# A change to a kernel

A Trainium2 kernel in raw Bass. Each change is traced through the code before it is run; then its result is given, and at the end why.

## The inputs

The reference program's inputs, by name, type and shape:

~~~text
L0_attn_x: float32 [2, 1024, 512]
L0_attn_Wq: float32 [512, 512]
L0_attn_bq: float32 [512]
L0_attn_Wk: float32 [512, 512]
L0_attn_bk: float32 [512]
L0_attn_Wv: float32 [512, 512]
L0_attn_bv: float32 [512]
L0_attn_Wo: float32 [512, 512]
L0_attn_bo: float32 [512]
L0_ffn_gate_w: float32 [1408, 512]
L0_ffn_up_w: float32 [1408, 512]
L0_ffn_down_w: float32 [512, 1408]
L0_ffn_gate_s: float32 [1408]
L0_ffn_up_s: float32 [1408]
L0_ffn_down_s: float32 [512]
~~~

## The kernel

This version passes the check below. Parts that the changes do not touch are left out, as marked.

~~~python
from contextlib import ExitStack
import concourse.bass as bass
from concourse import mybir
ALU = mybir.AluOpType
ACT = mybir.ActivationFunctionType
AX_X = mybir.AxisListType.X
F32 = mybir.dt.float32
F32R = mybir.dt.float32r
BF16 = mybir.dt.bfloat16
I32 = mybir.dt.int32
P = 128
NB, S, H = 2, 1024, 512
NH, D = 16, 32
INTER = 1408
KC = H // P
IT = INTER // P
CH = 512
CC = S // CH
TJ = CH // P
KT = S // P
HEADS = NB * NH
HALF = P // (D // 2)
VW = 2 * D
SCALE = float(1.0 / (D ** 0.5))
# ... lines 25 to 27 left out
SLOTS = 4
K_DOT = 3 * D
# ... lines 30 to 33 left out
for qt in range(KT):
# ... lines 35 to 46 left out
ST_PIECES = [(0, 0, 512, 0), (0, 512, 512, 512), (1, 128, 384, 128), (1, 512, 512, 512),
             (2, 256, 384, 256), (2, 640, 384, 640), (7, 768, 256, 896), (3, 384, 384, 384), (3, 768, 256, 768),
             (6, 768, 256, 768), (4, 512, 512, 512), (5, 640, 384, 640)]
NPC = len(ST_PIECES)
NS = NPC - 1
assert len(S_BANKS) == NPC
EARLY_QK = (0, 0, 1, 1, 1, 1, 1, 1)
EARLY_V = (2, 4, 5, 6)
EARLY = [(0, i) for i in range(NPC) if i != M_ENTRY] + [(1, i) for i in range(NPC)]
assert sum(EARLY_QK + EARLY_V) == len(EARLY)
def s_before(entry):
    return entry - (entry > M_ENTRY)
P_STRIDE = S + P
P_SIZE = KT // 2 * P_STRIDE
P_OFF = [kt * P_STRIDE if 2 * kt < KT else (KT - kt) * S for kt in range(KT)]
P_LOW = max(i for i, piece in enumerate(ST_PIECES) if 2 * piece[0] < KT)
PAIRS = HEADS // 2
GROUPS = HEADS // 4
PV_AFTER = ((3, 9), (3, 9))
TEST_AFTER = (4, 4)
PV_GROUPS = [
    (0, [[("vl", 0)], [("vl", 1)], [("vl", 2)], [("vl", 3)]]),
    (1, [[("v", 0), ("w", 4)], [("v", 1), ("l", None)], [("v", 2), ("l", 4)], [("v", 3), ("l", 5)], [("w", 5)]]),
# ... lines 70 to 89 stand in the diff
W_COLS = H // 2
WARM = 9
LATE_STATS = 4
FFN_PIECE = 3 * FFN_COLS // HEADS
assert IT * H == FFN_COLS
def transformer_block(nc, x, wq, wk, wv, wo, bqk, bv, bo, ffn, gs, us, ds, cos, sin, shift_rows, out):
    ctx = ExitStack()
    with ctx:
        def sb(name, shape, dt, scope=ctx):
            return scope.enter_context(nc.sbuf_tensor(name, shape, dt))
        def sem(name):
            return ctx.enter_context(nc.semaphore(name))
        scratch = nc.dram_tensor("qk_scratch", [2, HEADS, D // 2, 6, S], F32, kind="Internal").ap()
        shift_copy = nc.dram_tensor("shift_copy", [1 + K_ALL - K_DOT, SLOTS * S], F32, kind="Internal").ap()
        ffn_copy = nc.dram_tensor("ffn_copy", [P, 3 * FFN_COLS], F32, kind="Internal").ap()
        rec_rows = nc.dram_tensor("rec_rows", [GROUPS, 4, S], F32, kind="Internal").ap()
# ... lines 106 to 108 left out
        moments = sb("moments", [P, 2 * NB * CC * TJ, 2], F32)
        std = sb("std", [P, TJ], F32)
        rstd = sb("rstd", [P, 2 * NB * CC * TJ], F32)
# ... lines 112 to 119 left out
        row_max = sb("row_max", [P, 2, KT, 2], F32)
        max8 = sb("max8", [P, KT], F32)
        neg_T = sb("neg_T", [LO_AT + KT, 2, P], F32R)
        neg_hi_T, neg_lo_T = neg_T[0:KT, :, :], neg_T[LO_AT:LO_AT + KT, :, :]
        l_cols = sb("l_cols", [P, 4, KT], F32)
        sb("to_256", [P, 8], F32)
        with ExitStack() as under_xT:
            masked = sb("masked", [P, 2, 512], BF16, under_xT)
            o_raw = sb("o_raw", [P, 2, S + 2 * QW], F32, under_xT)
            flag_st = sb("flag_st", [P, FFN_PIECE], F32, under_xT)
        with ExitStack() as xT_scope:
            xT_hi = sb("xT_hi", [P, KC, CH], F32R, xT_scope)
            xT_lo = sb("xT_lo", [P, KC, CH], F32R, xT_scope)
        sb("under_xT_rest", [P, 2 * KC * CH + 64], F32)
        with ExitStack() as under_wo_st:
            w_st = sb("w_st", [P, 2, KC, W_COLS], F32, under_wo_st)
# ... lines 136 to 143 stand in the diff
            xr = sb("xr", [P, CC, TJ, H], F32, after_v)
        with ExitStack() as stage_c2:
            silu = sb("silu", [P, 2, CH], F32, stage_c2)
            hid = sb("hid", [P, 2, CH], F32, stage_c2)
            hid_hi = sb("hid_hi", [P, 3, CH], F32R, stage_c2)
            hid_lo = sb("hid_lo", [P, 3, CH], F32R, stage_c2)
            y_sb = sb("y_sb", [P, TJ, H], F32, stage_c2)
        v_sb = sb("v_sb", [P, NB, KT, H], F32)
        with ExitStack() as before_q:
            xU_hi = sb("xU_hi", [P, KC, CH], F32R, before_q)
            xU_lo = sb("xU_lo", [P, KC, CH], F32R, before_q)
        with ExitStack() as after_q:
            wo_hi = sb("wo_hi", [P, KC, H], F32R, after_q)
            wo_lo = sb("wo_lo", [P, KC, H], F32R, after_q)
        q_st = sb("q_st", [P, SLOTS, S], F32R)
        with ExitStack() as after_two_k:
            wo_st = sb("wo_st", [P, KC, H], F32, after_two_k)
        with ExitStack() as after_k:
            x2_0 = sb("x2_0", [P, KT, H], F32, after_k)
        k_st = sb("k_st", [P, SLOTS, S], F32R)
        with ExitStack() as under_slots:
            xn = sb("xn", [P, TJ, H], F32, under_slots)
        with ExitStack() as after_slots:
            bo_sb = sb("bo_sb", [P, H], F32, after_slots)
            ds_sb = sb("ds_sb", [P, H], F32, after_slots)
        v_slot = sb("v_slot", [P, SLOTS, KT, VW], F32)
        with ExitStack() as under_p:
            w_split = [[sb(f"w_{part}{m}", [P, KC, H], F32R, under_p) for part in ("hi", "lo")] for m in range(3)]
# ... lines 172 to 174 left out
            x_st = sb("x_st", [P, TJ, H], F32, under_p)
            cos_sb = sb("cos_sb", [P, S], F32, under_p)
            sin_sb = sb("sin_sb", [P, S], F32, under_p)
            ecos = sb("ecos", [P, 2, CH], F32, under_p)
            osin = sb("osin", [P, 2, CH], F32, under_p)
        with ExitStack() as after_p:
            wg_sb = sb("wg_sb", [P, KC, INTER], F32R, after_p)
            wu_sb = sb("wu_sb", [P, KC, INTER], F32R, after_p)
            wd_sb = sb("wd_sb", [P, IT, H], F32R, after_p)
            rec_last = sb("rec_last", [P, S], F32, after_p)
        p32 = sb("p32", [P, SLOTS * P_SIZE], F32)
# ... lines 186 to 191 left out
        with ExitStack() as after_o:
            x2_1 = sb("x2_1", [P, KT, H], F32, after_o)
        o_T = sb("o_T", [P, GROUPS, S], F32)
# ... lines 195 to 213 left out
        ln_stats = sem("ln_stats")
        ln_moments = sem("ln_moments")
        ln_std = sem("ln_std")
        ln_rstd = sem("ln_rstd")
        ln_done = sem("ln_done")
        x2_tokens = sem("x2_tokens")
        t_ps = sem("t_ps")
        t_hi = sem("t_hi")
        t_lo = sem("t_lo")
        qk_ps = sem("qk_ps")
        eo_ready = sem("eo_ready")
        rope_done = sem("rope_done")
        rot_hi = sem("rot_hi")
        rot_lo = sem("rot_lo")
        scr_out = [sem(f"scr_out{k}") for k in range(2)]
# ... lines 229 to 235 stand in the diff
        q_rows = sem("q_rows")
        k_rows = sem("k_rows")
        row_max_init = sem("row_max_init")
        head_in = [sem(f"head_in{k}") for k in range(SLOTS)]
        s_ps = sem("s_ps")
        s_max = sem("s_max")
        max_ready = sem("max_ready")
        max_T_ps = sem("max_T_ps")
        max_hi = sem("max_hi")
        max_T = sem("max_T")
        max_in = [sem(f"max_in{k}") for k in range(SLOTS)]
        st_ps = sem("st_ps")
        exp_done = sem("exp_done")
        p_low_masked = sem("p_low_masked")
        p_high_masked = sem("p_high_masked")
        p_sum_step = sem("p_sum_step")
        p_summed = sem("p_summed")
        p_sum_read = sem("p_sum_read")
        pv_part = [sem(f"pv_part{k}") for k in range(PARTS)]
        o_evac = sem("o_evac")
        o_moved = [sem(f"o_moved{k}") for k in range(2)]
# ... lines 257 to 259 left out
        o_joined = sem("o_joined")
        o_scaled = sem("o_scaled")
        wo_in = sem("wo_in")
# ... lines 263 to 270 left out
        xr_in = [sem(f"xr_in{k}") for k in range(NB * CC)]
# ... lines 272 to 287 left out
        N_CH = NB * CC
        block = ctx.enter_context(nc.Block())
        def stage_a_done(eng):
            eng.wait_ge(v_ready, N_CH * TJ)
# ... lines 292 to 297 left out
        def chunks(eng):
            with eng.Fori(0, NB) as b:
                for cc in range(CC):
                    yield b, cc, b * CC + cc
# ... lines 302 to 307 left out
        def o_bank(u, part):
            return (O_BANK, ST_BANK + 2, ST_BANK)[part] if u == PAIRS - 1 else O_BANK
        def rec_of(g):
            if g == GROUPS - 1:
                return rec_last[:, :]
            return o_T[:, GROUPS - 1, :] if g < GROUPS - 2 else k_st[:, (HEADS - 2) % SLOTS, :].bitcast(F32)
# ... lines 314 to 317 left out
        def x2_tile(c, j):
            b, cc = divmod(c, CC)
            return (x2_0, x2_1)[b][:, cc * TJ + j, :]
        @block.sync
        def _(sp):
            def load_x(dst, c):
                b, cc = divmod(c, CC)
# ... lines 325 to 327 left out
            for n in range(6):
                if n >= 2:
                    sp.wait_ge(w_lo_done, n - 1)
                src = (wq, wk, wv)[n // 2].rearrange("p (k h) -> p k h", h=H)[:, :, n % 2 * W_COLS:(n % 2 + 1) * W_COLS]
# ... lines 332 to 345 left out
            def load_late():
                sp.wait_ge(w_lo_done, 4)
                sp.wait_ge(v_lo_done, 2)
                sp.dma_start(bv_sb[:, :], bv.partition_broadcast(P)).then_inc(bv_in, 16)
                sp.wait_ge(shift_copied, 16)
                sp.dma_start(k_st[K_DOT:K_ALL, :, :].rearrange("p t s -> p (t s)").bitcast(F32), shift_copy[1:, :]).then_inc(k_rows, 16)
            for c in range(N_CH):
                b, cc = divmod(c, CC)
                if c == N_CH - 1:
                    sp.wait_ge(v_ps, TJ * c)
                    for k in range(2):
                        sp.wait_ge(scr_out[k], 48 * 2 * CC)
                    for t in range(SLOTS):
                        load_head(t, t)
                    sp.dma_start(q_st[K_DOT + 2:K_ALL, :, :].rearrange("p t s -> p (t s)").bitcast(F32), shift_copy[0:1, :]).then_inc(q_rows, 16)
                for p in range(4):
                    if p == 3 and c + 2 < N_CH:
                        sp.wait_ge(ln_done, c + 3)
                        load_x(x_st[:, :, :], c + 2).then_inc(x_in, 16)
                    heads = scratch[p // 2, b * NH + p % 2 * HALF:b * NH + (p % 2 + 1) * HALF, :, :, cc * CH:(cc + 1) * CH].rearrange("h i r s -> (h i) r s")
                    sp.wait_ge(rot_hi, 4 * c + p + 1)
                    for r in HI_ROWS[p // 2]:
                        sp.dma_start(heads[:, r:r + 2, :], st_hi[:, p % 2, :, :].bitcast(F32)).then_inc(scr_out[p % 2], 16)
                    sp.wait_ge(rot_lo, 4 * c + p + 1)
                    r = LO_ROWS[p // 2]
                    sp.dma_start(heads[:, r:r + 2, :], st_lo[:, p % 2, :, :].bitcast(F32)).then_inc(scr_out[p % 2], 16)
                if c == 0:
                    load_late()
            def load_max(u):
                sp.wait_ge(max_T, u + 1)
# ... lines 376 to 394 stand in the diff
                for a in range(2):
                    row = VW * a + D
                    sp.dma_start(l_cols[:, 2 + a, :], o_raw[row:row + 1, u % 2, 0:S].rearrange("o (p e) -> o p e", e=KT)).then_inc(o_moved[u % 2], 16)
                for a in range(2):
                    sp.dma_start(o_T[(2 + a) * D:(3 + a) * D, GROUPS - 1, :], o_raw[VW * a:VW * a + D, u % 2, 0:S]).then_inc(o_moved[u % 2], 16)
            def store_rec(g):
                sp.wait_ge(l_rec, g + 1)
                sp.dma_start(rec_rows[g].rearrange("h (p e) -> p h e", e=KT), l_cols[:, :, :]).then_inc(l_out, 16)
            def load_rec(g):
                sp.wait_ge(l_out, 16 * (g + 1))
                if g > 0:
                    sp.wait_ge(o_scaled, g)
                if g == GROUPS - 2:
                    sp.wait_ge(st_ps, NPC * (HEADS - 1))
# ... lines 409 to 425 stand in the diff
                else:
# ... lines 427 to 432 stand in the diff
                    sp.dma_start(ds_sb[:, :], ds.partition_broadcast(P)).then_inc(c_in, 16)
                    sp.wait_ge(v_copied, HEADS)
                    load_x(xr[:, 0, :, :], 0).then_inc(xr_in[0], 16)
                if t % 4 == 3 and t >= 7:
                    load_rec((t - 7) // 4)
                if t + SLOTS == NH:
                    for k in range(2):
                        sp.wait_ge(scr_out[k], 48 * 2 * N_CH)
                if t + SLOTS < HEADS:
                    sp.wait_ge(st_ps, NPC * (t + 1))
                    load_head(t + SLOTS, t % SLOTS)
            load_max(0)
            for t in range(HEADS):
                b_step(t)
            move_pair(PAIRS - 2)
            sp.wait_ge(pv_part[2], part_done(2, PAIRS))
            move_last_pair()
            store_rec(GROUPS - 1)
            load_rec(GROUPS - 1)
            load_x(xr[:, 1, :, :], 1).then_inc(xr_in[1], 16)
            sp.wait_ge(ffn_copied, 16 * HEADS)
# ... lines 454 to 456 left out
            for k in range(CC):
                sp.wait_ge(x2_ready, TJ * (k + 1))
                load_x(xr[:, k, :, :], CC + k).then_inc(xr_in[CC + k], 16)
# ... lines 460 to 464 left out
                    sp.dma_start(out[bass.ds(b, 1), cc * CH + j * P:cc * CH + (j + 1) * P, :].rearrange("o p h -> (o p) h"), y_sb[:, j, :]).then_inc(y_out[j], 16)
            for j in range(TJ):
                sp.wait_ge(y_out[j], 16 * N_CH)
        @block.gpsimd
        def _(pool):
            pool.memset(ident[:, :], 0.0)
            pool.memset(mask_qk[:, :], 0.0)
            pool.memset(eps[:, :], LN_EPS).then_inc(consts, 1)
            pool.wait_ge(consts, 1)
            pool.affine_select(out=ident[:, :], in_=ident[:, :], compare_op=ALU.not_equal, fill=1.0, base=0,
                               pattern=[[-1, P]], channel_multiplier=1)
            pool.affine_select(out=mask_qk[:, :], in_=mask_qk[:, :], compare_op=ALU.is_ge, fill=NEG, base=512 - P,
                               pattern=[[-1, 512]], channel_multiplier=1).then_inc(consts, 1)
            pool.wait_ge(const_in, 80)
            def value_weight_lo(n):
# ... lines 480 to 491 stand in the diff
                    pool.wait_ge(eo_ready, n + 1)
                    if n >= 2:
                        pool.wait_ge(rot_lo, n - 1)
                    pool.tensor_tensor(rot[:, p % 2, 0, :], ecos[:, p % 2, :], osin[:, p % 2, :], ALU.subtract)
# ... lines 496 to 522 stand in the diff
                base = t % SLOTS * P_SIZE
                low = p32[:, base:base + P_SIZE].rearrange("p (j w) -> p j w", w=P_STRIDE)[:, :, 0:P]
                pool.wait_ge(exp_done, NPC * t + P_LOW + 1)
                pool.affine_select(out=low, in_=low, compare_op=ALU.is_ge, fill=0.0, base=0,
                                   pattern=[[0, KT // 2], [1, P]], channel_multiplier=-1).then_inc(p_low_masked, 1)
            def sum_p(t):
                def second_half(kt):
# ... lines 530 to 541 stand in the diff
                high = p32[:, base + P:base + P + KT // 2 * S].rearrange("p (j w) -> p j w", w=S)[:, :, S - P:S]
                pool.wait_ge(exp_done, NPC * (t + 1))
                pool.affine_select(out=high, in_=high, compare_op=ALU.is_ge, fill=0.0, base=0,
# ... lines 545 to 558 stand in the diff
                    xt = xr[:, c % CC, j, :]
                    pool.tensor_tensor(xt, xt, bo_sb[:, :], ALU.add).then_inc(xr_ready, 1)
            pool.wait_ge(c_in, 32)
            add_bias(0)
            scale_group(GROUPS - 2)
            scale_last_group()
            add_bias(1)
            add_bias(2)
            add_bias(3)
            stage_c1_done(pool)
            for c in range(N_CH):
                for i in range(IT):
                    pool.wait_ge(hid_hi_done, IT * c + i + 1)
                    pool.wait_ge(down_ps, IT * c + max(i - 2, 0))
                    pool.tensor_tensor(hid_lo[:, i % 3, :], hid[:, i % 2, :], hid_hi[:, i % 3, :].bitcast(F32), ALU.subtract).then_inc(hid_lo_done, 1)
                for j in range(0, TJ, 2):
                    pool.wait_ge(y_scaled, TJ * c + j + 1)
                    pool.tensor_tensor(y_sb[:, j, :], y_sb[:, j, :], x2_tile(c, j), ALU.add).then_inc(y_ready[j], 1)
        @block.scalar
        def _(act):
# ... lines 579 to 582 left out
            def first_std(half):
                act.wait_ge(ln_moments, half + 1)
                act.activation(std[:, 2 * half:2 * half + 2], moments[:, 2 * half:2 * half + 2, 1], ACT.Sqrt, bias=eps[:, 0:1]).then_inc(ln_std, 1)
# ... lines 586 to 591 left out
            def weight_hi(n):
                m, cols = n // 2, slice(n % 2 * W_COLS, (n % 2 + 1) * W_COLS)
                act.wait_ge(w_in[n % 2], 16 * (n // 2 + 1))
                act.copy(w_hi[m][:, :, cols], w_st[:, n % 2, :, :]).then_inc(w_hi_done, 1)
# ... lines 596 to 604 left out
            for c in range(N_CH):
                b, cc = divmod(c, CC)
# ... lines 607 to 618 left out
                elif c < N_CH - 1:
# ... lines 620 to 628 left out
                def max_high(u):
                    act.wait_ge(max_T_ps, u + 1)
                    act.activation(neg_hi_T[:, u % 2, :], ps[0:KT, M_BANK, 0:P], ACT.Copy, scale=-1.0).then_inc(max_hi, 1)
                def values(j):
                    act.wait_ge(v_ps, TJ * c + j + 1)
                    act.copy(v_sb[:, b, cc * TJ + j, :], ps[:, MM_BANK + j, :]).then_inc(v_ready, 1)
                if c + 1 < N_CH:
                    for j in range(TJ):
                        values(j)
                        for k in next_tiles(c, j):
                            transposed_hi(c + 1, k)
                        if j == 1:
                            high(3)
                else:
                    for j in range(TJ):
                        values(j)
                        if j == 2:
                            max_high(0)
            def exp_piece(t, i):
                kt, q0, w, keep = ST_PIECES[i]
                act.wait_ge(st_ps, NPC * t + i + 1)
                at = t % SLOTS * P_SIZE + P_OFF[kt] + keep - P * kt
                act.activation(p32[:, at:at + q0 + w - keep], ps[:, ST_BANK + i % ST_RING, keep - q0:w], ACT.Exp, scale=SCALE).then_inc(exp_done, 1)
# ... lines 652 to 662 stand in the diff
                    act.copy(dst[:, :, part - 1, :], src.rearrange("p (s c) -> p s c", c=QW)).then_inc(o_evac, 1)
            def next_max(t):
                if t >= 1:
                    act.wait_ge(max_in[(t - 1) % SLOTS], 32 * ((t - 1) // SLOTS + 1))
# ... lines 667 to 673 stand in the diff
                        next_max(t)
                    if t % 2 == 0 and t >= 2 and i == PV_AFTER[0][0]:
                        evacuate((t - 2) // 2, 0)
                    if t % 2 == 0 and t >= 2 and i == PV_AFTER[0][1]:
                        evacuate((t - 2) // 2, 1)
                    if t % 2 == 1 and t >= 3 and i == PV_AFTER[1][1]:
                        evacuate((t - 3) // 2, 2)
            act.wait_ge(exp_loaded, 1)
            stage_a_done(act)
            for t in range(HEADS):
                b_step(t)
            def output_weight_hi(half):
                rows = slice(half * KC // 2, (half + 1) * KC // 2)
                act.copy(wo_hi[:, rows, :], wo_st[:, rows, :]).then_inc(wo_hi_done, 1)
            act.wait_ge(wo_in, 16)
            act.wait_ge(st_ps, NPC * HEADS)
            output_weight_hi(0)
            def o_hi(c, j):
                b, cc = divmod(c, CC)
                cols = slice(cc * CH + j * P, cc * CH + (j + 1) * P)
                act.copy(oT_hi[:, :, j * P:(j + 1) * P], o_T[:, b * KC:(b + 1) * KC, cols]).then_inc(o_hi_done, 1)
            evacuate(PAIRS - 1, 0)
# ... lines 696 to 699 left out
            evacuate(PAIRS - 1, 1)
            evacuate(PAIRS - 1, 2)
# ... lines 702 to 731 left out
        def _(dve):
# ... lines 733 to 753 left out
            def first_stats(half):
                for j in (2 * half, 2 * half + 1):
# ... lines 756 to 758 left out
                dve.wait_ge(ln_stats, half + 1)
                for j in (2 * half, 2 * half + 1):
                    ins = dve.bn_aggr(moments[:, j, :], stats[:, j, :])
                ins.then_inc(ln_moments, 1)
            def first_tokens(half):
                pair = slice(2 * half, 2 * half + 2)
                dve.wait_ge(ln_std, half + 1)
                dve.reciprocal(rstd[:, pair], std[:, pair]).then_inc(ln_rstd, 1)
                dve.wait_ge(ln_rstd, half + 1)
                for j in (2 * half, 2 * half + 1):
                    ins = normalize(0, j, xn[:, j, :], x_st[:, j, :])
                ins.then_inc(ln_done, 1)
            def transposed_lo(n, j):
                tile = slice(j * P, (j + 1) * P)
# ... lines 773 to 777 left out
            def weight_lo(n):
                m, cols = n // 2, slice(n % 2 * W_COLS, (n % 2 + 1) * W_COLS)
                dve.wait_ge(w_hi_done, n + 1)
                dve.tensor_tensor(w_lo[m][:, :, cols], w_st[:, n % 2, :, :], w_hi[m][:, :, cols].bitcast(F32), ALU.subtract).then_inc(w_lo_done, 1)
            def max_piece(u, i):
                if i != M_ENTRY:
# ... lines 784 to 788 left out
                    for qt, k0, w, part in S_BANKS[i]:
                        kept = min(w, P * (qt + 1) - k0)
                        scores, dst = ps[:, S_BANK + i % S_RING, col:col + kept], row_max[:, u % 2, qt, part:part + 1]
                        if k0 + w > P * qt:
                            ins = dve.tensor_tensor_reduce((masked_a if u < 2 else masked)[:, s_before(i) % 2, col:col + kept], scores, mask_qk[:, 512 - kept:512], 1.0, NEG, ALU.add, ALU.max, dst)
# ... lines 794 to 802 left out
            def max_low(u):
                dve.wait_ge(max_hi, u + 1)
                dve.scalar_tensor_tensor(out=neg_lo_T[:, u % 2, :], in0=ps[0:KT, M_BANK, 0:P], scalar=-1.0,
# ... lines 806 to 825 left out
            for c in range(N_CH):
                cc = c % CC
                pos = slice(cc * CH, (cc + 1) * CH)
                def rotate(p):
# ... lines 830 to 833 left out
                    for bank, dst, trig, bias in ((0, ecos, cos_sb, 0), (0, esin, sin_sb, 0), (1, osin, sin_sb, 1), (1, ocos, cos_sb, 1)):
                        ins = dve.scalar_tensor_tensor(out=dst[:, p % 2, :], in0=ps[:, MM_BANK + 2 * (p % 2) + bank, :],
                                                       scalar=bqk_sb[:, 2 * p + bias:2 * p + bias + 1], in1=trig[:, pos], op0=ALU.add, op1=ALU.mult)
# ... lines 837 to 856 left out
                elif c < N_CH - 1:
# ... lines 858 to 877 left out
                        transposed_lo(c + 1, j)
                else:
                    early(7, 11)
                low(3)
            early(11, len(EARLY))
            dve.wait_ge(v_ps, N_CH * TJ)
            def test_weights(t):
                dve.wait_ge(flag_in, 16 * (t + 1))
                for half in range(2):
                    if t == 0 and half == 0:
                        dve.wait_ge(flag_init, 1)
                    else:
                        dve.wait_ge(flag_done, 2 * t + half)
                    cols = slice(half * FFN_PIECE // 2, (half + 1) * FFN_PIECE // 2)
                    dve.scalar_tensor_tensor(out=flag_bits[:, :], in0=flag_st[:, cols].bitcast(I32), scalar=(1 << 12) - 1,
# ... lines 893 to 899 stand in the diff
                    if t + 2 < HEADS:
                        max_piece(t + 2, i)
                    if t < HEADS - 1 and i == 0:
                        whole_max(t + 1)
                    if t < HEADS - 1 and i == M_ENTRY:
# ... lines 905 to 911 stand in the diff
            test_weights(HEADS - 1)
            dve.wait_ge(flag_done, 2 * HEADS)
            dve.tensor_reduce(flag_part[:, :], flag_bits[:, :], AX_X, ALU.max).then_inc(flag_done, 1)
            for half in range(2):
                rows = slice(half * KC // 2, (half + 1) * KC // 2)
                dve.wait_ge(wo_hi_done, half + 1)
                dve.tensor_tensor(wo_lo[:, rows, :], wo_st[:, rows, :], wo_hi[:, rows, :].bitcast(F32), ALU.subtract).then_inc(wo_lo_done, 1)
            def o_lo(c, j):
                b, cc = divmod(c, CC)
                cols = slice(cc * CH + j * P, cc * CH + (j + 1) * P)
                tile = slice(j * P, (j + 1) * P)
                dve.wait_ge(o_hi_done, TJ * c + j + 1)
                dve.tensor_tensor(oT_lo[:, :, tile], o_T[:, b * KC:(b + 1) * KC, cols], oT_hi[:, :, tile].bitcast(F32), ALU.subtract).then_inc(o_lo_done, 1)
            for j in range(TJ):
                o_lo(0, j)
            reciprocals(GROUPS - 1)
# ... lines 928 to 935 left out
            def residual(c, j):
                dve.wait_ge(o_ps, TJ * c + j + 1)
                dve.wait_ge(xr_ready, TJ * c + j + 1)
                if (c, j) == (1, 0):
                    dve.wait_ge(o_scaled, GROUPS - 1)
                dve.tensor_tensor(x2_tile(c, j), ps[:, j, :], xr[:, c % CC, j, :], ALU.add).then_inc(x2_ready, 1)
# ... lines 942 to 970 left out
            for c in range(N_CH):
# ... lines 972 to 998 left out
                def add_x2(j):
                    dve.wait_ge(y_scaled, TJ * c + j + 1)
                    dve.tensor_tensor(y_sb[:, j, :], y_sb[:, j, :], x2_tile(c, j), ALU.add).then_inc(y_ready[j], 1)
# ... lines 1002 to 1008 left out
        def _(pe):
# ... lines 1010 to 1023 left out
            def score_bank(u, i):
                if i == 0:
                    pe.wait_ge(head_in[u % SLOTS], 32 * (u // SLOTS + 1))
                if i == M_ENTRY + S_RING and u >= 1:
                    pe.wait_ge(max_T, u)
                elif i == M_ENTRY + S_RING:
                    pe.wait_ge(s_max, NS * u + s_before(M_ENTRY - S_RING) + 1)
                elif i >= S_RING:
                    pe.wait_ge(s_max, NS * u + s_before(i - S_RING) + 1)
                elif u > 0:
                    pe.wait_ge(s_max, NS * u - S_RING + i + 1)
                col = 0
                slot = u % SLOTS
# ... lines 1037 to 1041 left out
            def transpose_max(v):
                pe.wait_ge(max_ready, v + 1)
                if v + 1 < HEADS:
# ... lines 1045 to 1047 left out
                pe.transpose(ps[0:KT, M_BANK, 0:P], max8[:, :], ident[:, :]).then_inc(max_T_ps, 1)
# ... lines 1049 to 1054 left out
            def first_products(terms):
                for half in range(2):
                    tokens = slice(half * CH // 2, (half + 1) * CH // 2)
                    pe.wait_ge(w_hi_done, 1)
                    pe.wait_ge(t_hi, 2 * half + 2)
                    for k, (part, xT) in enumerate(terms):
                        if k == 1:
                            pe.wait_ge(w_lo_done, 1)
                        elif k == 2:
                            pe.wait_ge(t_lo, 2 * half + 2)
                        for eo in range(2):
                            for kc in range(KC):
                                ins = pe.matmul(ps[:, MM_BANK + eo, tokens], w_split[0][part][:, kc, eo * P:(eo + 1) * P], xT[:, kc, tokens],
                                                start=(k == 0 and kc == 0), stop=(k == 2 and kc == KC - 1))
                ins.then_inc(qk_ps, 1)
            def a_chunk(c):
# ... lines 1071 to 1075 left out
                for p in range(4):
# ... lines 1077 to 1080 left out
                    if p < 2 and c > 0:
                        pe.wait_ge(v_ready, TJ * c - 2 + 2 * p)
                    elif p >= 2:
                        pe.wait_ge(eo_ready, 4 * c + p - 1)
                    m, half = p // 2, p % 2
                    for eo in range(2):
                        cols = slice((2 * half + eo) * P, (2 * half + eo + 1) * P)
                        ins = product(ps[:, MM_BANK + 2 * half + eo, :],
                                      [(w_split[m][part][:, kc, cols], xT[:, kc, :]) for part, xT in terms for kc in range(KC)],
# ... lines 1090 to 1092 left out
                        if last:
                            n = 2 * p + eo
                            early(sum(EARLY_QK[:n]), sum(EARLY_QK[:n + 1]))
                pe.wait_ge(v_lo_done, 2)
                for j in range(TJ):
                    pe.wait_ge(eo_ready, 4 * c + 3 + j // 2)
                    tile = slice(j * P, (j + 1) * P)
                    product(ps[:, MM_BANK + j, :],
                            [(xT[:, kc, tile], w_split[2][part][:, kc, :]) for part, xT in terms for kc in range(KC)]).then_inc(v_ps, 1)
                    if last:
                        n = sum(EARLY_QK)
                        early(n + sum(EARLY_V[:j]), n + sum(EARLY_V[:j + 1]))
                    elif next_tiles(c, j):
# ... lines 1106 to 1114 left out
            def shifted_piece(t, i):
                kt, q0, w, keep = ST_PIECES[i]
                slot = t % SLOTS
                if i == 0:
                    pe.wait_ge(max_in[slot], 32 * (t // SLOTS + 1))
                if t > 0 or i >= ST_RING:
                    pe.wait_ge(exp_done, NPC * t + i - ST_RING + 1)
                pe.matmul(ps[:, ST_BANK + i % ST_RING, 0:w], k_st[0:K_ALL, slot, kt * P:(kt + 1) * P], q_st[0:K_ALL, slot, q0:q0 + w],
                          start=True, stop=True).then_inc(st_ps, 1)
            def output_product(u, a, part, kind, kt):
                slot, bank = (2 * u + a) % SLOTS, o_bank(u, part)
                q_end = S // 2 if part == 0 else S // 2 + QW * part
                q_low = 0 if part == 0 else q_end - QW
                q0 = q_low if kt is None else max(P * kt, q_low)
                if kt is None:
                    probs = p_sum[:, (2 * u + a) % SUM_SLOTS, q0 - S // 2:q_end - S // 2]
                else:
                    at = slot * P_SIZE + P_OFF[kt] + q0 - P * kt
                    probs = p32[:, at:at + q_end - q0]
                row = VW * a
                if kind == "vl":
                    rows, weights, col = slice(row, row + VW), v_slot[:, slot, kt, :], q0 - q_low
                elif kind == "v":
                    rows, weights, col = slice(row, row + D), v_slot[:, slot, kt, 0:D], q0 - q_low
                elif kind == "l":
                    rows, weights, col = slice(row + D, row + VW), v_slot[:, slot, 0, D:VW], q0 - q_low
                else:
                    rows, weights, col = slice(row + D, row + VW), v_slot[:, slot, kt, 0:D], QW + q0 - q_low
                ins = pe.matmul(ps[rows, bank, col:col + q_end - q0], weights, probs,
                                start=((kind, part, kt) in PV_FIRST), stop=((kind, part, kt) in PV_LAST), skip_group_check=True)
                if kt is None and part == 2:
                    ins.then_inc(p_sum_read, 1)
# ... lines 1147 to 1160 stand in the diff
                elif group < PARTS and PARTS * u + part > 0:
                    pe.wait_ge(o_evac, PARTS * u + part)
                for products in rounds:
                    for a in range(2):
                        for kind, kt in products:
                            output_product(u, a, part, kind, kt)
            def b_step(t):
                for i in range(NPC):
                    if i != M_ENTRY and t + 2 < HEADS:
                        score_bank(t + 2, i)
                    if t < HEADS:
                        shifted_piece(t, i)
                    if i == M_ENTRY - 1 and t < HEADS - 1:
                        transpose_max(t + 1)
                    if t >= 2 and i in PV_AFTER[t % 2]:
                        output_products(t // 2 - 1, t % 2 * len(PV_AFTER[0]) + PV_AFTER[t % 2].index(i))
            pe.wait_ge(q_rows, 16)
            pe.wait_ge(k_rows, 16)
            pe.wait_ge(v_ready, N_CH * TJ)
            for t in range(HEADS + 2):
                b_step(t)
            pe.wait_ge(wo_lo_done, 2)
            for c in range(N_CH):
                for j in range(TJ):
                    if c == 0 and j == 0:
                        pe.wait_ge(s_max, NS * HEADS)
                        pe.wait_ge(max_T, HEADS)
                        pe.wait_ge(exp_done, NPC * HEADS)
                    if c + 1 == N_CH:
                        if j == 0:
                            pe.wait_ge(o_evac, PARTS * PAIRS)
# ... lines 1192 to 1194 left out
                    tile = slice(j * P, (j + 1) * P)
# ... lines 1196 to 1198 left out
                    product(ps[:, j, :],
                            [(oT[:, kc, tile], (wo_hi, wo_lo)[part][:, kc, :]) for part, oT in THREE_O for kc in range(KC)]).then_inc(o_ps, 1)
                if c == 0:
                    pe.wait_ge(flag_done, 2 * HEADS + 1)
                    pe.transpose(ps[0:1, FLAG_BANK, 0:P], flag_part[:, :], ident[:, :]).then_inc(flag_T, 1)
            def ffn_products(dt):
# ... lines 1205 to 1208 left out
                def gate_up(c, i):
# ... lines 1210 to 1212 left out
                    cols = slice(i * P, (i + 1) * P)
                    for k, (w, done) in enumerate(((wg_sb, g_ps), (wu_sb, u_ps))):
                        product(ps[:, T_BANK + 2 * (i % 2) + k, :],
                                [(t(w[:, kc, cols]), t(xT[:, kc, :])) for kc in range(KC) for xT in (xT_hi, xT_lo)]).then_inc(done, 1)
                def down(c, i, first):
                    if i == 0 and first:
                        pe.wait_ge(down_in, 16)
                    elif i == 0:
# ... lines 1221 to 1223 left out
                    for j in range(TJ):
                        tile = slice(j * P, (j + 1) * P)
# ... lines 1226 to 1231 left out
                def c2_chunk(c, first=False, last=False):
# ... lines 1233 to 1243 left out
                    for half in range(2):
                        if not last:
                            pe.wait_ge(hid_ready, IT * c + IT - 1 + half)
                            for j in range(2 * half, 2 * half + 2):
                                pe.wait_ge(x2_tokens, TJ * (c + 1) + j + 1)
                                transpose_tile(N_CH + 1, j, xst_c[:, j, :])
                        down(c, IT - 3 + half, first)
# ... lines 1251 to 1261 left out
def kernel(L0_attn_x, L0_attn_Wq, L0_attn_bq, L0_attn_Wk, L0_attn_bk, L0_attn_Wv, L0_attn_bv, L0_attn_Wo, L0_attn_bo,
# ... lines 1263 to 1268 left out
    order = np.arange(H).reshape(2, HALF, D // 2, 2).transpose(0, 3, 1, 2).reshape(-1)
    def per_partition(v, n):
        return np.ascontiguousarray(np.asarray(v).reshape(n, P).T)
    inv_freq = (1.0 / np.float32(10000.0) ** (np.arange(D // 2, dtype=np.float32) / np.float32(D // 2))).astype(np.float32)
    freqs = np.arange(S, dtype=np.float32)[None, :] * inv_freq[:, None]
    wq, wk = np.asarray(L0_attn_Wq), np.asarray(L0_attn_Wk)
    arrays = {
        "x": np.ascontiguousarray(L0_attn_x),
        "wq": rows_on_partitions(wq[order].T), "wk": rows_on_partitions(wk[order].T),
        "wv": rows_on_partitions(np.asarray(L0_attn_Wv).T), "wo": rows_on_partitions(np.asarray(L0_attn_Wo).T),
# ... lines 1279 to 1283 left out
        "shift_rows": np.concatenate([np.full((1, SLOTS * S), SHIFT, np.float32), np.ones((K_ALL - K_DOT, SLOTS * S), np.float32)]),
# ... lines 1285 to 1287 left out
    out = nc.dram_tensor("out", (NB, S, H), F32, kind="ExternalOutput").ap()
# ... lines 1289 to 1291 left out
~~~

## The check

Each version is built for the chip and then run in the instruction-level simulator with its race detector on. The run must end, and the outputs must be finite and agree with the reference within bounds. A version can fail by a data race, a semaphore race, a deadlock, NaN or inf, wrong values, a read of memory that it has not written, or a refusal by the build. The simulator fills memory that was never written with NaN and refuses most reads of bytes that still belong to an earlier tile.

## Change 1, to the kernel above

~~~diff
--- before.py
+++ after.py
@@ -70,20 +70,23 @@
     (2, [[("v", 0), ("w", 6)], [("v", 1), ("l", None)], [("v", 2), ("l", 4)]]),
     (2, [[("v", 3), ("l", 5)], [("v", 4), ("l", 6)], [("v", 5), ("l", 7)], [("w", 7)]]),
 ]
-PV_TAIL = [
+PLAIN = (0, PAIRS - 1)
+PV_PLAIN = [
     PV_GROUPS[0],
     (1, [[("vl", kt)] for kt in range(6)]),
     (2, [[("vl", kt)] for kt in range(4)]),
     (2, [[("vl", kt)] for kt in range(4, 8)]),
 ]
-assert len(PV_GROUPS) == len(PV_TAIL) == len(PV_AFTER[0]) + len(PV_AFTER[1])
+assert len(PV_GROUPS) == len(PV_PLAIN) == len(PV_AFTER[0]) + len(PV_AFTER[1])
 PV_FIRST = {("vl", 0, 0), ("vl", 1, 0), ("vl", 2, 0), ("v", 1, 0), ("w", 1, 4), ("v", 2, 0), ("w", 2, 6)}
 PV_LAST = {("vl", 0, 3), ("vl", 1, 5), ("vl", 2, 7), ("v", 1, 3), ("l", 1, 5), ("w", 1, 5), ("v", 2, 5), ("l", 2, 7), ("w", 2, 7)}
 PARTS = 3
 PART_DONE = (2, 4, 4)
 QW = 256
 def part_done(part, pairs):
-    return PART_DONE[part] * pairs if part == 0 or pairs < PAIRS else PART_DONE[part] * (PAIRS - 1) + 2
+    return sum(2 if u in PLAIN else PART_DONE[part] for u in range(pairs))
+def moved(k, pairs):
+    return sum(64 if 2 * n + k in PLAIN else 96 for n in range(pairs))
 SUM_KT = KT // 2
 SUM_SLOTS = 3
 FFN_COLS = KC * INTER
@@ -136,8 +139,8 @@
         with ExitStack() as after_wo:
             xst_c = sb("xst_c", [P, TJ, H], F32, after_wo)
         p_sum = sb("p_sum", [P, SUM_SLOTS, S // 2], F32)
-        o_w = [sb(f"o_w{k}", [P, S // 2], F32) for k in range(2)]
-        bv_sb = o_w[1]
+        o_w = sb("o_w", [P, S // 2], F32)
+        bv_sb = sb("bv_sb", [P, H], F32)
         with ExitStack() as after_v:
             oT_hi = sb("oT_hi", [P, KC, CH], F32R, after_v)
             oT_lo = sb("oT_lo", [P, KC, CH], F32R, after_v)
@@ -229,7 +232,6 @@
         v_ps = sem("v_ps")
         v_ready = sem("v_ready")
         bv_in = sem("bv_in")
-        v_biased = sem("v_biased")
         slot_ones = sem("slot_ones")
         v_copied = sem("v_copied")
         shift_copied = sem("shift_copied")
@@ -376,19 +378,19 @@
                 slot = u % SLOTS
                 for part, rows in enumerate((neg_hi_T, neg_lo_T)):
                     sp.dma_start(q_st[K_DOT + part:K_DOT + part + 1, slot, :].bitcast(F32), rows[:, u % 2, :].bitcast(F32)).then_inc(max_in[slot], 16)
-            def move_pair(u, heads=range(2)):
+            def move_pair(u):
                 sp.wait_ge(o_evac, PARTS * (u + 1))
-                if u == 2:
-                    sp.wait_ge(v_biased, N_CH * TJ)
                 if u % 2 == 0 and u >= 2:
                     sp.wait_ge(l_out, 16 * (u // 2))
-                for a in heads:
+                    sp.wait_ge(o_joined, u // 2)
+                for a in range(2):
                     t = 2 * u + a
                     rows = slice(t % 4 * D, (t % 4 + 1) * D)
                     v_rows, l_rows = slice(VW * a, VW * a + D), slice(VW * a + D, VW * (a + 1))
                     sp.dma_start(o_T[rows, t // 4, :], o_raw[v_rows, u % 2, 0:S]).then_inc(o_moved[u % 2], 16)
                     sp.dma_start(l_cols[:, t % 4, :], o_raw[VW * a + D:VW * a + D + 1, u % 2, 0:S].rearrange("o (p e) -> o p e", e=KT)).then_inc(o_moved[u % 2], 16)
-                    sp.dma_start(o_w[t // 4 % 2][rows, :], o_raw[l_rows, u % 2, S:S + 2 * QW]).then_inc(o_moved[u % 2], 16)
+                    if u not in PLAIN:
+                        sp.dma_start(o_w[rows, :], o_raw[l_rows, u % 2, S:S + 2 * QW]).then_inc(o_moved[u % 2], 16)
             def move_last_pair():
                 u = PAIRS - 1
                 sp.wait_ge(o_evac, PARTS * PAIRS)
@@ -409,17 +411,8 @@
                 for h in range(4):
                     sp.dma_start(rec_of(g)[h * D:(h + 1) * D, :], rec_rows[g, h].partition_broadcast(D)).then_inc(rec_in, 16)
             def b_step(t):
-                if t % 2 == 0 and t >= 4:
-                    move_pair((t - 4) // 2, (0,))
                 if t + 1 < HEADS:
                     load_max(t + 1)
-                if t % 2 == 0 and t >= 4:
-                    move_pair((t - 4) // 2, (1,))
-                if t % 4 == 3 and t >= 7:
-                    store_rec((t - 7) // 4)
-                if t == HEADS - 2:
-                    sp.wait_ge(st_ps, NPC * t)
-                    sp.dma_start(wo_st[:, :, :], wo).then_inc(wo_in, 16)
                 cols = slice(t * FFN_PIECE, (t + 1) * FFN_PIECE)
                 if t == 0:
                     stage_a_done(sp)
@@ -427,6 +420,13 @@
                     sp.wait_ge(flag_done, 2 * t)
                 sp.dma_start(flag_st[:, :], ffn[:, cols]).then_inc(flag_in, 16)
                 sp.dma_start(ffn_copy[:, cols], ffn[:, cols]).then_inc(ffn_copied, 16)
+                if t % 2 == 0 and t >= 4:
+                    move_pair((t - 4) // 2)
+                if t % 4 == 3 and t >= 7:
+                    store_rec((t - 7) // 4)
+                if t == HEADS - 2:
+                    sp.wait_ge(st_ps, NPC * t)
+                    sp.dma_start(wo_st[:, :, :], wo).then_inc(wo_in, 16)
                 if t == HEADS - 1:
                     sp.wait_ge(pv_part[2], part_done(2, PAIRS - 1))
                     sp.dma_start(bo_sb[:, :], bo.partition_broadcast(P)).then_inc(c_in, 16)
@@ -480,12 +480,6 @@
                 cols = slice(n % 2 * W_COLS, (n % 2 + 1) * W_COLS)
                 pool.wait_ge(w_hi_done, n + 1)
                 pool.tensor_tensor(w_lo[2][:, :, cols], w_st[:, n % 2, :, :], w_hi[2][:, :, cols].bitcast(F32), ALU.subtract).then_inc(v_lo_done, 1)
-            def add_value_bias(n):
-                b, kt = divmod(n, KT)
-                if n == 0:
-                    pool.wait_ge(bv_in, 16)
-                pool.wait_ge(v_ready, n + 1)
-                pool.tensor_tensor(v_sb[:, b, kt, :], v_sb[:, b, kt, :], bv_sb[:, :], ALU.add).then_inc(v_biased, 1)
             for c in range(N_CH):
                 for p in range(4):
                     n = 4 * c + p
@@ -496,27 +490,37 @@
                     pool.tensor_tensor(rot[:, p % 2, 1, :], ocos[:, p % 2, :], esin[:, p % 2, :], ALU.add).then_inc(rope_done, 1)
                     if n < 2:
                         value_weight_lo(4 + n)
-                    if c > 0:
-                        add_value_bias(TJ * (c - 1) + p)
             pool.wait_ge(t_ps, TJ * N_CH)
             pool.memset(v_slot[:, :, :, D:VW], 1.0).then_inc(slot_ones, 1)
             pool.wait_ge(slot_ones, 1)
             def copy_v(t):
                 b, h = divmod(t, NH)
-                pool.wait_ge(v_biased, TJ * CC * (b + 1))
+                pool.wait_ge(v_ready, TJ * CC * (b + 1))
                 if t >= SLOTS:
-                    pool.wait_ge(pv_part[2], PART_DONE[2] * ((t - SLOTS) // 2 + 1))
-                pool.tensor_copy(v_slot[:, t % SLOTS, :, 0:D], v_sb[:, b, :, h * D:(h + 1) * D]).then_inc(v_copied, 1)
+                    pool.wait_ge(pv_part[2], part_done(2, (t - SLOTS) // 2 + 1))
+                if t == 0:
+                    pool.wait_ge(bv_in, 16)
+                cols = slice(h * D, (h + 1) * D)
+                pool.tensor_tensor(v_slot[:, t % SLOTS, :, 0:D], v_sb[:, b, :, cols], bv_sb[:, cols].unsqueeze(1).to_broadcast([P, KT, D]),
+                                   ALU.add).then_inc(v_copied, 1)
+            def join_group(g):
+                for k in range(2):
+                    pool.wait_ge(o_moved[k], moved(k, g + 1))
+                rows = slice(2 * D if g == 0 else 0, 4 * D)
+                if g == 0:
+                    pool.wait_ge(p_low_masked, 8)
+                pool.tensor_tensor(o_T[rows, g, S // 2:S], o_T[rows, g, S // 2:S], o_w[rows, :], ALU.add).then_inc(o_joined, 1)
+                if g == 0:
+                    pool.wait_ge(o_joined, 1)
             def scale_group(g):
                 pool.wait_ge(rec_in, 64 * (g + 1))
-                pool.tensor_tensor(o_T[:, g, S // 2:S], o_T[:, g, S // 2:S], o_w[g % 2][:, :], ALU.add).then_inc(o_joined, 1)
                 pool.wait_ge(o_joined, g + 1)
                 pool.tensor_tensor(o_T[:, g, :], o_T[:, g, :], rec_of(g), ALU.mult).then_inc(o_scaled, 1)
             def scale_last_group():
                 g, half = GROUPS - 1, S // 2
                 pool.wait_ge(rec_in, 64 * (g + 1))
                 pool.tensor_tensor(o_T[:, g, 0:half], o_T[:, g, 0:half], rec_of(g)[:, 0:half], ALU.mult).then_inc(o_scaled, 1)
-                pool.tensor_tensor(o_T[0:2 * D, g, half:S], o_T[0:2 * D, g, half:S], o_w[g % 2][0:2 * D, :], ALU.add).then_inc(o_joined, 1)
+                pool.tensor_tensor(o_T[0:2 * D, g, half:S], o_T[0:2 * D, g, half:S], o_w[0:2 * D, :], ALU.add).then_inc(o_joined, 1)
                 pool.wait_ge(o_joined, g + 1)
                 pool.tensor_tensor(o_T[:, g, half:S], o_T[:, g, half:S], rec_of(g)[:, half:S], ALU.mult).then_inc(o_scaled, 1)
             def mask_low(t):
@@ -530,12 +534,12 @@
                     at = t % SLOTS * P_SIZE + P_OFF[kt] + S // 2 - P * kt
                     return p32[:, at:at + S // 2]
                 total = p_sum[:, t % SUM_SLOTS, :]
-                if t >= SUM_SLOTS:
-                    pool.wait_ge(p_sum_read, 2 * ((t - SUM_SLOTS) // 2 + 1))
+                if t >= SUM_SLOTS + 2:
+                    pool.wait_ge(p_sum_read, 2 * ((t - 2 - SUM_SLOTS) // 2 + 1))
                 pool.tensor_tensor(total, second_half(0), second_half(1), ALU.add).then_inc(p_sum_step, 1)
-                pool.wait_ge(p_sum_step, 2 * t + 1)
+                pool.wait_ge(p_sum_step, 2 * t - 3)
                 pool.tensor_tensor(total, total, second_half(2), ALU.add).then_inc(p_sum_step, 1)
-                pool.wait_ge(p_sum_step, 2 * t + 2)
+                pool.wait_ge(p_sum_step, 2 * t - 2)
                 pool.tensor_tensor(total, total, second_half(3), ALU.add).then_inc(p_summed, 1)
             def mask_high(t):
                 base = t % SLOTS * P_SIZE
@@ -545,14 +549,14 @@
                                    pattern=[[0, KT // 2], [1, P]], channel_multiplier=-1).then_inc(p_high_masked, 1)
             for t in range(HEADS):
                 copy_v(t)
+                mask_low(t)
                 if t % 4 == 0 and t >= 8:
                     scale_group((t - 8) // 4)
-                mask_low(t)
-                if t < HEADS - 2:
+                if t % 4 == 3 and t >= 7:
+                    join_group((t - 7) // 4)
+                if t // 2 not in PLAIN:
                     sum_p(t)
                 mask_high(t)
-                if t < TJ:
-                    add_value_bias(TJ * (N_CH - 1) + t)
             def add_bias(c):
                 pool.wait_ge(xr_in[c], 16)
                 for j in range(TJ):
@@ -652,11 +656,11 @@
             def evacuate(u, part):
                 act.wait_ge(pv_part[part], part_done(part, u + 1))
                 if u >= 2:
-                    act.wait_ge(o_moved[u % 2], 96 * (u // 2))
+                    act.wait_ge(o_moved[u % 2], moved(u % 2, u // 2))
                 src = ps[:, o_bank(u, part), :]
                 if part == 0:
                     act.copy(o_raw[:, u % 2, 0:S // 2], src).then_inc(o_evac, 1)
-                elif u == PAIRS - 1:
+                elif u in PLAIN:
                     act.copy(o_raw[:, u % 2, S // 2 + QW * (part - 1):S // 2 + QW * part], src[:, 0:QW]).then_inc(o_evac, 1)
                 else:
                     dst = o_raw[:, u % 2, S // 2:S + 2 * QW].rearrange("p (s q c) -> p s q c", s=2, c=QW)
@@ -667,7 +671,7 @@
                 max_high(t + 1)
             def b_step(t):
                 if t >= SLOTS:
-                    act.wait_ge(pv_part[2], PART_DONE[2] * ((t - SLOTS) // 2 + 1))
+                    act.wait_ge(pv_part[2], part_done(2, (t - SLOTS) // 2 + 1))
                 for i in range(NPC):
                     exp_piece(t, i)
                     if i == M_AFTER and t + 1 < HEADS:
@@ -893,7 +897,7 @@
                                              in1=flag_bits[:, :], op0=ALU.bitwise_and, op1=ALU.bitwise_or).then_inc(flag_done, 1)
             def reciprocals(g):
                 for k in range(2):
-                    dve.wait_ge(o_moved[k], 96 * (g + 1) - (32 if (g, k) == (GROUPS - 1, 1) else 0))
+                    dve.wait_ge(o_moved[k], moved(k, g + 1))
                 dve.reciprocal(l_cols[:, :, :], l_cols[:, :, :]).then_inc(l_rec, 1)
             def b_step(t):
                 for i in range(NPC):
@@ -905,7 +909,7 @@
                         max_low(t + 1)
                     if t > 0 and i == TEST_AFTER[t % 2]:
                         test_weights(t - 1)
-                    if t % 4 == 3 and t >= 7 and i == 2:
+                    if t % 4 == 3 and t >= 7 and i == 6:
                         reciprocals((t - 7) // 4)
             for t in range(HEADS):
                 b_step(t)
@@ -1147,14 +1151,14 @@
                 if (kind, part, kt) in PV_LAST and kind != "l":
                     ins.then_inc(pv_part[part], 1)
             def output_products(u, group):
-                part, rounds = (PV_TAIL if u == PAIRS - 1 else PV_GROUPS)[group]
+                part, rounds = (PV_PLAIN if u in PLAIN else PV_GROUPS)[group]
                 if group == 0:
                     pe.wait_ge(exp_done, NPC * (2 * u + 1) + P_LOW + 1)
                     pe.wait_ge(v_copied, 2 * u + 2)
                     pe.wait_ge(p_low_masked, 2 * u + 2)
                 elif group == 1:
-                    if u < PAIRS - 1:
-                        pe.wait_ge(p_summed, 2 * u + 2)
+                    if u not in PLAIN:
+                        pe.wait_ge(p_summed, 2 * u)
                     pe.wait_ge(p_high_masked, 2 * u + 2)
                 if group < PARTS and u == PAIRS - 1 and part > 0:
                     pe.wait_ge(exp_done, NPC * HEADS)
~~~

### Trace

1. The hunks, in order.
- Constants: `PV_TAIL` becomes `PV_PLAIN`. `PLAIN = (0, 15)`, since `HEADS` = 32, `PAIRS` = 16, `GROUPS` = 8. `part_done` is a sum, and `moved` is new.
- Allocation: two `o_w` buffers become one `o_w` plus a separate `bv_sb`.
- Semaphores: `v_biased` goes.
- sync: `move_pair` takes whole pairs, drops the `v_biased` wait, waits `o_joined`, and skips `o_w` for plain pairs. In `b_step` the moves come after the flag loads.
- gpsimd: `add_value_bias` goes and the bias moves into `copy_v`. `join_group` is new, `scale_group` loses its add, `sum_p` counts shift, and the step order changes.
- scalar, vector, tensor: the waits on scalar and vector use `moved` and `part_done`. `reciprocals` moves to i = 6. Pair 0 uses the plain product list.

2. `pv_part` counts. A plain pair increments on ("vl",0,3), ("vl",1,5) and ("vl",2,7), once per `a`, so 2 per part. A normal pair gives 2 for part 0. For parts 1 and 2 it gives 4 each (the "v" and "w" ends, with "l" excluded). `part_done(2,1)` = 2, `part_done(2,2)` = 6, `part_done(2,16)` = 2+56+2 = 60. These match the increments. `copy_v(4)` and ACT step 4 wait for 2, which pair 0 posts in PE step 3.

3. Pair 0's products. Part 1 runs kt 0..5 and part 2 kt 0..7, with starts in `PV_FIRST`. kt = 0 spans all 256 columns, so `src[:, 0:QW]` is fully written before the copy. Pair 0 stays in `O_BANK` and waits `o_evac` 1 and 2 before parts 1 and 2. ACT evacuates part 0 at step 2, i = 3, and PE needs it at i = 9. `p_high_masked` 2 orders the probabilities. No cycle arises here.

4. `sum_p` now runs for t = 2..29. At t = 2 its first increment makes `p_sum_step` 1 and the wait is 2·2−3 = 1; the next wait is 2. At t = 29 the waits are 55 and 56, and 27 heads before it gave 54. `p_summed` after head 2u+1 is 2u, which is the PE wait: pair 1 waits 2, pair 14 waits 28.

5. Slot reuse in `p_sum`: head 5 reuses head 2's slot and waits 2·((5−2−3)//2+1) = 2, pair 1's two reads. Head 6 reuses head 3's slot and waits 2. Head 7 reuses head 4's and waits 4, pair 2. PE increments at ("l", None) in part 2, after part 1's reads. The count is exact.

6. `moved`. A plain pair posts 4 DMAs = 64; a normal pair posts 6 = 96. `moved(0,1)` = 64 and `moved(1,1)` = 96. `moved(1,8)` = 7·96+64 = 736, the old 96·8−32. `moved(0,8)` is 736 too, because pair 0 is now short. `evacuate(15, …)` waits `moved(1,7)` = 672, pairs 1 to 13.

7. Does the single `o_w` get overwritten early? Group 0 takes only pair 1's rows 64:128 at sync step 6. `join_group(0)` in Pool step 7 waits `moved(0,1)` and `moved(1,1)`, and adds rows 64:128 only, so unwritten rows 0:64 are not read. Pair 2 moves at sync step 8 behind `sp.wait_ge(o_joined, u // 2)`, i.e. 1. Pair 3 follows on the same queue. Pair 14, after the loop, waits `o_joined` 7; `join_group(6)` is at t = 31. The write-after-read closes.

8. Deadlock around the new wait? Sync step 8 needs Pool step 7, which needs `p_low_masked` 8 (its own `mask_low(7)`, just issued) and pair 1 moved at sync step 6. `mask_low(7)` needs ACT step 7 up to piece 8, which needs `max_in` for head 7 from `load_max(7)`, sync step 6, issued before the moves. Nothing leads back to sync step 8.

9. The moved flag wait: sync step t waits `flag_done` 2t before moving. `test_weights(t-1)` gives it at DVE step t, i = 4. DVE there needs scores of head t+2, loaded at sync step t−2. PE step t at i = 3 needs `o_evac` of an evacuation ACT did at step t−1, whose own `o_moved` wait is on a pair moved at least three steps before. No cycle. `reciprocals(0)` at DVE step 7 needs moves from sync step 6, and `store_rec(0)` follows in sync step 7.

10. Pool order at t = 8: `mask_low(8)` precedes `scale_group(0)`. The latter waits `rec_in` 64 from sync step 7. ACT reaches piece 8 of head 8 after `evacuate(3,0)`, which needs v_copied 8 and p_low_masked 8, both from step 7. It closes. `scale_group(g)` finds `o_joined` g+1 already posted, and the join's waits ordered the DMA writes of `o_T`.

11. The last group: `scale_last_group` waits `rec_in` 512, which follows `reciprocals(7)` and so all of `moved(k,8)`. It joins rows 0:64 of pair 14, making `o_joined` 8, as awaited. `o_T` group 7 holds reciprocals until `scale_group(5)`; `load_rec(6)` waited `o_scaled` 6 on sync before `move_pair(14)`.

12. Bias. `bv_sb` is loaded by `load_late` and `copy_v(0)` waits `bv_in` 16. The operand is [P, 8, 32] with a zero step in the middle, against `v_sb[:, b, :, cols]` of equal shape; all are SBUF, legal for GpSimd. `v_ready` 8 or 16 covers the batch. `v_sb` values lack the bias now, and every head gets it once. The printed code uses `v_biased` nowhere else.

13. Space and aliases. `p_sum` takes 6144 bytes, `o_w` 2048, `bv_sb` 2048, the old total, so later addresses stay. `xst_c` (8192 bytes) and `w_st` lie under `p_sum` and `o_w`. Group 7 used `o_w[1]`, beyond `xst_c`; it now uses bytes 6144 to 8192, under `xst_c[:, 3, :]`. Can a token write to `xst_c` meet the last join's read?

14. Those writes stand in omitted DVE lines. In printed code, `residual(1,0)` waits `xr_ready` 5, from `add_bias(1)`, which Pool issues after `scale_last_group()`. Each Q7 core works through its share in order, as the Trainium skill's GPSIMD page states, so that completion from all cores puts the join's read behind. Chunks 2 and 3 need group 7 scaled as input data. Only a write of chunk 0's tokens ahead of chunk 1's residual could race, and the printed lines show none. The point stays partly open.

15. Partial-partition join: rows 64:128 start at a 32-aligned quadrant and match across operands. For g = 0 the waits on both sides order it against neighbouring Pool work. `bv_sb` is overwritten by nobody.

16. Weighing: the counts, slots and queue cycles close. The riskiest new access is the single `o_w`, closed against later moves by `sp.wait_ge(o_joined, u // 2)`. Its new overlap with `xst_c` rests on hidden order, with no printed conflict. The forecast is a pass, with a data race as the remaining risk.

Verdict before the run: it passes the check (chance of passing: 77 in 100).

### Result

The version passed the check. It also gave the right result on a Trainium2 chip.

## Why change 1 passed

A near version failed with a data race:

~~~text
RaceCondition: Serialization hazard (Pool instruction with Q7 core 4 reading SBUF partitions 64-79 then Pool instruction with Q7 core 0 reading SBUF partitions 64-79): the earlier instruction is Pool instruction #83 and engine Pool is only synchronized with Pool instructions through #79 when the current instruction issues; two Q7 cores both reading, or both writing, the same 16 SBUF partitions at the same time can corrupt data and hang the Pool engine (seen on trn2 hardware). Make the Pool engine wait for the earlier instruction's completion before it issues the current one.
Earlier instruction:
[cut]
~~~

From that version to this one:

~~~diff
--- before.py
+++ after.py
@@ -508,5 +508,9 @@
                     pool.wait_ge(o_moved[k], moved(k, g + 1))
                 rows = slice(2 * D if g == 0 else 0, 4 * D)
+                if g == 0:
+                    pool.wait_ge(p_low_masked, 8)
                 pool.tensor_tensor(o_T[rows, g, S // 2:S], o_T[rows, g, S // 2:S], o_w[rows, :], ALU.add).then_inc(o_joined, 1)
+                if g == 0:
+                    pool.wait_ge(o_joined, 1)
             def scale_group(g):
                 pool.wait_ge(rec_in, 64 * (g + 1))
~~~

The riskiest place is `join_group(0)`. Pair 0 is plain and moves no `o_w` rows, so the first join covers only `slice(2 * D, 4 * D)`, partitions 64 to 127. The deciding rule comes from the message: two Q7 cores reading, or both writing, the same 16 partitions at once is a hazard. In a Pool compute instruction the cores are counted from the operand's start partition, so in this join core 0 serves 64-79. In a full-height instruction core 4 serves them.

The near version lacked both waits, and its message names exactly that overlap: core 4, then core 0, on 64-79. The earlier instruction, #83, is likely `mask_low(7)`, the call just before `join_group(0)`. `pool.wait_ge(p_low_masked, 8)` makes that instruction finish first. `pool.wait_ge(o_joined, 1)` keeps `sum_p(7)`, again full height, from starting before the join ends. No run of a version lacking only the second wait is shown. Later joins start at partition 0, so each core keeps its own 16 partitions and needs no such wait. The GPSIMD page supports the premise that consecutive Pool instructions are no barrier between cores.

The single `o_w` is kept right by `sp.wait_ge(o_joined, u // 2)`.

The trace in hindsight. The forecast was right. Step 15 came nearest: it says the waits on both sides order the g = 0 join against neighbouring Pool work. It gives no reason: the core shift for a start at partition 64 is missing, and the last step ranks `o_w` as the riskiest access instead. Recounted: `moved(1,8)` = 7·96 + 64 = 736, `part_done(2,16)` = 60, and the `sum_p(29)` waits are 55 and 56, all as traced. Step 14 rested on left-out DVE lines for writes to `xst_c`; the simulator reported no race there, and the chip run gave the right result.

To carry over. When a change adds a Pool compute instruction that starts at a partition other than 0, check that it waits for the preceding full-height Pool instruction and that the next one waits for it, since its cores are counted from its own start partition.
